# A change to a kernel

A Trainium2 kernel in raw Bass. Each change is traced through the code before it is run; then its result is given, and at the end why.

## The inputs

From the reference program:

~~~python
kernel_name = 'mk_xattn_seq_d1_seqx_r4_fa4a87'
_drawn_inputs = setup_inputs
def setup_inputs(seed: int=0):
    np.random.seed(seed)
    _w = jnp.asarray
    def _rec_inputs():
        import jax
        import jax.numpy as jnp
        _rk = jax.random.key(seed)
        x = -0.000125 + 0.9999 * jax.random.normal(jax.random.fold_in(_rk, 1), (16, 128, 1024), jnp.float32)
        _lenS = 128 - jax.random.randint(jax.random.fold_in(_rk, 7), (16,), 0, max(1, 128 // 4) + 1, jnp.int32)
        _lenS2 = 128 - jax.random.randint(jax.random.fold_in(_rk, 8), (16,), 0, max(1, 128 // 4) + 1, jnp.int32)
        _ctx_4096P = jax.random.normal(jax.random.fold_in(_rk, 11), (16, 16, 1024), jnp.float32)
        _ctx_4096c = jax.random.dirichlet(jax.random.fold_in(_rk, 511), 0.3 * jnp.ones((16,), jnp.float32), (16, 128))
        _ctx_4096t = jnp.einsum('bsk,bkd->bsd', _ctx_4096c, _ctx_4096P)
        _ctx_4096t = _ctx_4096t * jax.lax.rsqrt(jnp.mean(jnp.square(_ctx_4096t)) + 1e-12) * 0.953939
        ctx_4096 = -1.52775e-05 + 0.999936 * (_ctx_4096t + 0.3 * jax.random.normal(jax.random.fold_in(_rk, 611), (16, 128, 1024), jnp.float32))
        return (x, ctx_4096)
    x, ctx_4096 = _rec_inputs()
    def _L0_xattn_setup():
        import jax, jax.numpy as jnp
        import numpy as np
        B, C, N, H = (16, 128, 1024, 8)
        key = jax.random.key(seed)
        ks = jax.random.split(key, 10)
        s = 0.02
        return {'rgb_emb': jax.random.normal(ks[0], (B, C, N), jnp.float32), 'geo_emb': jax.random.normal(ks[1], (B, C, N), jnp.float32), 'wq_rgb': jax.random.normal(ks[2], (C, C), jnp.float32) * s, 'wk_rgb': jax.random.normal(ks[3], (C, C), jnp.float32) * s, 'wv_rgb': jax.random.normal(ks[4], (C, C), jnp.float32) * s, 'wq_point': jax.random.normal(ks[5], (C, C), jnp.float32) * s, 'wk_point': jax.random.normal(ks[6], (C, C), jnp.float32) * s, 'wv_point': jax.random.normal(ks[7], (C, C), jnp.float32) * s, 'proj_r2p': jax.random.normal(ks[8], (C, C), jnp.float32) * s, 'proj_p2r': jax.random.normal(ks[9], (C, C), jnp.float32) * s}
    _L0_xattn_all = _L0_xattn_setup()
    _L0_xattn_in = {k: v for k, v in _L0_xattn_all.items() if k in ('wq_rgb', 'wk_rgb', 'wv_rgb', 'wq_point', 'wk_point', 'wv_point', 'proj_r2p', 'proj_p2r')}
    del _L0_xattn_all
    return {'x': x, 'ctx_4096': ctx_4096, 'L0_xattn_wq_rgb': _L0_xattn_in['wq_rgb'], 'L0_xattn_wk_rgb': _L0_xattn_in['wk_rgb'], 'L0_xattn_wv_rgb': _L0_xattn_in['wv_rgb'], 'L0_xattn_wq_point': _L0_xattn_in['wq_point'], 'L0_xattn_wk_point': _L0_xattn_in['wk_point'], 'L0_xattn_wv_point': _L0_xattn_in['wv_point'], 'L0_xattn_proj_r2p': _L0_xattn_in['proj_r2p'], 'L0_xattn_proj_p2r': _L0_xattn_in['proj_p2r']}
def setup_inputs(seed=0):
    import zlib
    import numpy as np
    out = dict(_drawn_inputs(seed))
    spreads = {}
    factors = {'L0_xattn_wq_rgb': 8.0,
     'L0_xattn_wk_rgb': 8.0,
     'L0_xattn_wv_rgb': 5.733,
     'L0_xattn_wq_point': 8.0,
     'L0_xattn_wk_point': 8.0,
     'L0_xattn_wv_point': 6.041,
     'L0_xattn_proj_r2p': 5.559,
     'L0_xattn_proj_p2r': 5.836}
    for name, (base, spread) in spreads.items():
        noise = np.random.default_rng([zlib.crc32(name.encode()), seed]).standard_normal(out[name].shape)
        drawn = base * np.exp(spread * noise) if base else spread * noise
        out[name] = jnp.asarray(drawn.astype(out[name].dtype))
    for name, factor in factors.items():
        out[name] = (out[name] * factor).astype(out[name].dtype)
    return out
~~~

## The kernel

This version passes the check below.

~~~python
from contextlib import ExitStack
import concourse.bass as bass
from concourse import mybir
F32 = mybir.dt.float32
F32R = mybir.dt.float32r
ALU = mybir.AluOpType
ACT = mybir.ActivationFunctionType
P = 128
HEADS = 8
TILE = 128
BANK = 512
QUAD = 32
RAW_SLOTS = 6
SPLIT_SLOTS = 3
OUT_SLOTS = 5
PAIRS = 2
OFF_HEAD = -3.0e38
WARM = 42
WQR, WKR, WKP, WQP, PP, PR, WVP, WVR = range(8)
VECTOR_PAIRS = ((5, 6), (8, 9), (11, 12), (14, 15))
def bass_cross_channel_attention(nc: bass.Bass, x, ctx, weights, out):
    B, C, N = x.shape
    D = C // HEADS
    SCALE = float(D) ** -0.5
    HALF = N // 2
    TILES = N // TILE
    QUADS = P // QUAD
    on_vector = [b for pair in VECTOR_PAIRS for b in pair]
    on_tensor = [b for b in range(B) if b not in on_vector]
    assert C == P and HALF == BANK and B == 16 and on_tensor[0] == 0
    with ExitStack() as stack:
        def sb(name, shape, dt=F32):
            return stack.enter_context(nc.sbuf_tensor(name, shape, dt))
        def psum(name, shape):
            return stack.enter_context(nc.psum_tensor(name, shape, F32))
        def sem(name):
            return stack.enter_context(nc.semaphore(name))
        xz = sb("xz", [P, PAIRS, 2, N])
        gz = sb("gz", [P, PAIRS, 2, N])
        xt = sb("xt", [P, 2, N])
        gt = sb("gt", [P, 2, N])
        x_raw = sb("x_raw", [P, RAW_SLOTS, N])
        g_raw = sb("g_raw", [P, RAW_SLOTS, N])
        x_hi = sb("x_hi", [P, SPLIT_SLOTS, N], F32R)
        x_lo = sb("x_lo", [P, SPLIT_SLOTS, N], F32R)
        g_hi = sb("g_hi", [P, SPLIT_SLOTS, N], F32R)
        g_lo = sb("g_lo", [P, SPLIT_SLOTS, N], F32R)
        out_sb = sb("out_sb", [P, OUT_SLOTS, N])
        gram_hi = sb("gram_hi", [P, P], F32R)
        gram_lo = sb("gram_lo", [P, P], F32R)
        uv = sb("uv", [P, 2, P])
        scores = sb("scores", [P, 2, P])
        min_neg = sb("min_neg", [P, 2])
        expd = sb("expd", [P, 2, P])
        row_sum = sb("row_sum", [P, 2])
        row_inv = sb("row_inv", [P, 2])
        probs = sb("probs", [P, 2, P])
        y_sb = sb("y_sb", [P, 2, P])
        t_hi = sb("t_hi", [P, 2, 2, P], F32R)
        t_lo = sb("t_lo", [P, 2, 2, P], F32R)
        w_sb = sb("w_sb", [P, 8, P])
        wu_hi = sb("wu_hi", [P, 2, P], F32R)
        wu_lo = sb("wu_lo", [P, 2, P], F32R)
        warm = sb("warm", [P, P], mybir.dt.bfloat16)
        ident2 = sb("ident2", [P, 2, P])
        head_mask = sb("head_mask", [P, P])
        out_ps = psum("out_ps", [P, N])
        xt_ps = psum("xt_ps", [P, BANK])
        gt_ps = psum("gt_ps", [P, BANK])
        gram_bank = psum("gram_bank", [P, BANK])
        uv_bank = psum("uv_bank", [P, BANK])
        sy_bank = psum("sy_bank", [P, BANK])
        t_bank = psum("t_bank", [P, BANK])
        gram_ps = gram_bank[:, 0:P]
        uv_ps = uv_bank[:, 0:2 * P]
        s_ps = sy_bank[:, 0:2 * P]
        y_ps = sy_bank[:, 2 * P:4 * P]
        t_ps = t_bank[:, 0:2 * P]
        x_first = sem("x_first")
        g_first = sem("g_first")
        xz_loaded = [sem(f"xz_loaded{s}") for s in range(PAIRS)]
        gz_loaded = [sem(f"gz_loaded{s}") for s in range(PAIRS)]
        x_loaded = [sem(f"x_loaded{s}") for s in range(RAW_SLOTS)]
        g_loaded = [sem(f"g_loaded{s}") for s in range(RAW_SLOTS)]
        out_stored = [sem(f"out_stored{s}") for s in range(OUT_SLOTS)]
        last_stored = [sem(f"last_stored{half}") for half in range(2)]
        w_loaded = sem("w_loaded")
        wu_loaded = sem("wu_loaded")
        warm_ready = sem("warm_ready")
        wu_hi_ready = sem("wu_hi_ready")
        wu_lo_ready = sem("wu_lo_ready")
        ident_ready = sem("ident_ready")
        mask_ready = sem("mask_ready")
        xt_done = sem("xt_done")
        gt_done = sem("gt_done")
        xt_copied = sem("xt_copied")
        xt_turned = sem("xt_turned")
        gt_ready = sem("gt_ready")
        gram_done = sem("gram_done")
        gram_hi_ready = sem("gram_hi_ready")
        gram_lo_ready = sem("gram_lo_ready")
        uv_done = sem("uv_done")
        uv_copied = sem("uv_copied")
        s_done = sem("s_done")
        s_masked = sem("s_masked")
        exp_done = sem("exp_done")
        inv_done = sem("inv_done")
        probs_ready = sem("probs_ready")
        y_done = sem("y_done")
        y_copied = sem("y_copied")
        t_done = sem("t_done")
        t_summed = sem("t_summed")
        t_hi_ready = sem("t_hi_ready")
        t_lo_ready = sem("t_lo_ready")
        x_hi_ready = sem("x_hi_ready")
        g_hi_ready = sem("g_hi_ready")
        x_lo_ready = sem("x_lo_ready")
        g_lo_ready = sem("g_lo_ready")
        half_done = sem("half_done")
        half_copied = sem("half_copied")
        x_turn = x.rearrange("b (a k) (q m) -> q k (b a) m", a=QUADS, q=QUADS)
        g_turn = ctx.rearrange("b (a k) (q m) -> q k (b a) m", a=QUADS, q=QUADS)
        def load_turned(eng, src, dst, loaded, pair, quads):
            first = VECTOR_PAIRS[pair][0]
            for q in quads:
                into = dst[q * QUAD:(q + 1) * QUAD, pair % PAIRS, :, :]
                eng.dma_start(into.rearrange("p e (a m) -> p (e a) m", a=QUADS),
                              src[q][:, QUADS * first:QUADS * (first + 2), :]).then_inc(loaded[pair % PAIRS], 16)
        def pair_turned(eng, pair):
            eng.wait_ge(xt_turned, 4 * pair + 4)
            eng.wait_ge(gt_ready, 2 * VECTOR_PAIRS[pair][1] + 2)
        def x_turned_half(eng, b, half):
            if b in on_vector:
                eng.wait_ge(xt_turned, 2 * on_vector.index(b) + 1 + half)
            else:
                eng.wait_ge(xt_copied, 2 * on_tensor.index(b) + 1 + half)
        issued_in = {2 + 2 * pair if pair < PAIRS else VECTOR_PAIRS[pair - PAIRS][1] + 1: pair
                     for pair in range(len(VECTOR_PAIRS))}
        first, second = slice(0, HALF), slice(HALF, N)
        def plain_loaded(eng, b, loaded):
            eng.wait_ge(loaded[b % RAW_SLOTS], 16 * (b // RAW_SLOTS) + 16)
        block = stack.enter_context(nc.Block())
        @block.gpsimd
        def _(pool):
            nc.gpsimd.memset(ident2[:, :, :], 0.0).then_inc(ident_ready, 1)
            pool.wait_ge(ident_ready, 1)
            nc.gpsimd.affine_select(out=ident2[:, :, :], in_=ident2[:, :, :], compare_op=ALU.not_equal, fill=1.0,
                                    base=0, pattern=[[0, 2], [-1, P]], channel_multiplier=1).then_inc(ident_ready, 1)
            nc.gpsimd.memset(head_mask[:, :], 0.0).then_inc(mask_ready, 1)
            pool.wait_ge(mask_ready, 1)
            mask = head_mask[:, :].rearrange("p (h d) -> p h d", h=HEADS)
            nc.gpsimd.affine_select(out=mask, in_=mask, compare_op=ALU.is_ge, fill=OFF_HEAD, base=0,
                                    pattern=[[-D, HEADS], [0, D]], channel_multiplier=1).then_inc(mask_ready, 1)
            pool.wait_ge(mask_ready, 2)
            nc.gpsimd.affine_select(out=mask, in_=mask, compare_op=ALU.is_ge, fill=OFF_HEAD, base=D - 1,
                                    pattern=[[D, HEADS], [0, D]], channel_multiplier=-1).then_inc(mask_ready, 1)
            for b in range(B):
                raw_slot, slot = b % RAW_SLOTS, b % SPLIT_SLOTS
                if b >= SPLIT_SLOTS:
                    pool.wait_ge(half_done, 2 * (b - SPLIT_SLOTS) + 2)
                pool.wait_ge(x_hi_ready, b + 1)
                nc.gpsimd.tensor_tensor(x_lo[:, slot, :], x_raw[:, raw_slot, :], x_hi[:, slot, :].bitcast(F32),
                                        ALU.subtract).then_inc(x_lo_ready, 1)
                pool.wait_ge(g_hi_ready, b + 1)
                nc.gpsimd.tensor_tensor(g_lo[:, slot, :], g_raw[:, raw_slot, :], g_hi[:, slot, :].bitcast(F32),
                                        ALU.subtract).then_inc(g_lo_ready, 1)
        @block.sync
        def _(sp):
            def load_plain(b):
                slot = b % RAW_SLOTS
                sp.dma_start(x_raw[:, slot, :], x[b]).then_inc(x_loaded[slot], 16)
                sp.dma_start(g_raw[:, slot, :], ctx[b]).then_inc(g_loaded[slot], 16)
            def store(b):
                sp.wait_ge(half_copied, 2 * b + 2)
                sp.dma_start(out[b], out_sb[:, b % OUT_SLOTS, :]).then_inc(out_stored[b % OUT_SLOTS], 16)
            sp.dma_start(x_raw[:, 0, first], x[0][:, first]).then_inc(x_first, 16)
            sp.dma_start(x_raw[:, 0, second], x[0][:, second]).then_inc(x_loaded[0], 16)
            load_plain(1)
            sp.dma_start(w_sb[:, WQR:WKR + 1, :], weights[:, WQR:WKR + 1, :]).then_inc(wu_loaded, 16)
            load_plain(2)
            sp.dma_start(w_sb[:, WKP:, :], weights[:, WKP:, :]).then_inc(w_loaded, 16)
            load_plain(3)
            load_plain(4)
            for i in range(2, B + 4):
                for b in range(5, B):
                    if i == max(2, b - 1 if b in on_vector else b - 3):
                        if b >= RAW_SLOTS:
                            sp.wait_ge(x_lo_ready, b - RAW_SLOTS + 1)
                            sp.wait_ge(g_lo_ready, b - RAW_SLOTS + 1)
                        load_plain(b)
                x_pair, g_pair = issued_in.get(i), issued_in.get(i - 1)
                if x_pair is not None:
                    if x_pair >= PAIRS:
                        pair_turned(sp, x_pair - PAIRS)
                    load_turned(sp, x_turn, xz, xz_loaded, x_pair, (0, 1))
                if g_pair is not None:
                    load_turned(sp, g_turn, gz, gz_loaded, g_pair, (0, 1))
                if i >= 5:
                    store(i - 5)
            for half in range(2):
                sp.wait_ge(half_copied, 2 * B - 1 + half)
                cols = slice(half * HALF, (half + 1) * HALF)
                sp.dma_start(out[B - 1][:, cols], out_sb[:, (B - 1) % OUT_SLOTS, cols]).then_inc(last_stored[half], 16)
            for s in range(OUT_SLOTS):
                sp.wait_ge(out_stored[s], 16 * len(range(s, B - 1, OUT_SLOTS)))
            for half in range(2):
                sp.wait_ge(last_stored[half], 16)
        @block.tensor
        def _(pe):
            def turn(b, half, raw, first_loaded, loaded, ps, done):
                if b == 0 and half == 0:
                    pe.wait_ge(first_loaded, 16)
                else:
                    plain_loaded(pe, b, loaded)
                for t in range(TILES // 2):
                    cols = slice(half * HALF + t * TILE, half * HALF + (t + 1) * TILE)
                    last = nc.tensor.transpose(ps[:, t * TILE:(t + 1) * TILE], raw[:, b % RAW_SLOTS, cols],
                                               ident2[:, 0, :])
                last.then_inc(done, 1)
            def turn_half(b, half):
                n = on_tensor.index(b)
                if n or half:
                    pe.wait_ge(xt_copied, 2 * n + half)
                turn(b, half, x_raw, x_first, x_loaded, xt_ps, xt_done)
                if n or half:
                    pe.wait_ge(gt_ready, 2 * b + 1 if half else 2 * on_tensor[n - 1] + 2)
                turn(b, half, g_raw, g_first, g_loaded, gt_ps, gt_done)
            def gram_half(b, half):
                x_turned_half(pe, b, half)
                pe.wait_ge(gt_ready, 2 * b + 1 + half)
                if half == 0 and b >= 1:
                    pe.wait_ge(gram_lo_ready, b)
                for t in range(half * TILES // 2, (half + 1) * TILES // 2):
                    cols = slice(t * TILE, (t + 1) * TILE)
                    last = nc.tensor.matmul(gram_ps, xt[:, b % 2, cols], gt[:, b % 2, cols], start=(t == 0),
                                            stop=(t == TILES - 1))
                if half == 1:
                    last.then_inc(gram_done, 1)
            def last_parts(b, half, first=0, end=6):
                slot = b % SPLIT_SLOTS
                cols = slice(half * HALF, (half + 1) * HALF)
                parts = [(t_hi, 0, x_hi), (t_hi, 1, g_hi), (t_hi, 0, x_lo), (t_hi, 1, g_lo), (t_lo, 0, x_hi), (t_lo, 1, g_hi)]
                if half == 0:
                    pe.wait_ge(t_hi_ready, b + 1)
                if first == 0 and b >= 1:
                    pe.wait_ge(half_copied, 2 * (b - 1) + 1 + half)
                for n in range(first, end):
                    w, which, moving = parts[n]
                    if half == 0 and n == 2:
                        pe.wait_ge(x_lo_ready, b + 1)
                        pe.wait_ge(g_lo_ready, b + 1)
                    if half == 0 and n == 4:
                        pe.wait_ge(t_lo_ready, b + 1)
                    last = nc.tensor.matmul(out_ps[:, cols], w[:, b % 2, which, :], moving[:, slot, cols], start=(n == 0),
                                            stop=(n == len(parts) - 1))
                if end == len(parts):
                    last.then_inc(half_done, 1)
            def uv_product(s):
                pe.wait_ge(gram_lo_ready, s + 1)
                if s == 0:
                    pe.wait_ge(wu_lo_ready, 1)
                else:
                    pe.wait_ge(uv_copied, s)
                nc.tensor.matmul(uv_ps, gram_hi[:, :], wu_hi[:, :, :], start=True, stop=False)
                nc.tensor.matmul(uv_ps, gram_hi[:, :], wu_lo[:, :, :], start=False, stop=False)
                nc.tensor.matmul(uv_ps, gram_lo[:, :], wu_hi[:, :, :], start=False, stop=True).then_inc(uv_done, 1)
            def y_product(y):
                if y >= 1:
                    pe.wait_ge(y_copied, y)
                pe.wait_ge(probs_ready, y + 1)
                for a, wv in enumerate((WVP, WVR)):
                    last = nc.tensor.matmul(y_ps[:, a * P:(a + 1) * P], probs[:, a, :], w_sb[:, wv, :],
                                            start=True, stop=True)
                last.then_inc(y_done, 1)
            pe.wait_ge(warm_ready, 1)
            for _ in range(WARM):
                nc.tensor.matmul(out_ps[:, 0:P], warm[:, :], warm[:, :], start=True, stop=True)
            pe.wait_ge(ident_ready, 2)
            for i in range(B + 4):
                g, s, y, l = i - 1, i - 2, i - 3, i - 4
                if l >= 0:
                    if l != B - 2:
                        last_parts(l, 0)
                    if l < B - 3 or l == B - 1:
                        last_parts(l, 1)
                if 0 <= s < B and l >= 0:
                    uv_product(s)
                if i in on_tensor:
                    turn_half(i, 0)
                if 0 <= s < B and l < 0:
                    uv_product(s)
                if 0 <= y < B and i not in on_tensor:
                    y_product(y)
                if i == B + 2:
                    last_parts(B - 2, 1, 0, 3)
                if 0 <= g < B:
                    gram_half(g, 0)
                if 0 <= y < B and i in on_tensor:
                    y_product(y)
                if i in on_tensor:
                    turn_half(i, 1)
                if 0 <= y < B:
                    pe.wait_ge(y_copied, y + 1)
                    if y >= 1:
                        pe.wait_ge(t_lo_ready, y)
                    nc.tensor.matmul(t_ps[:, 0:P], y_sb[:, 1, :], w_sb[:, PR, :], start=True, stop=True)
                    nc.tensor.matmul(t_ps[:, P:2 * P], y_sb[:, 0, :], w_sb[:, PP, :], start=True,
                                     stop=True).then_inc(t_done, 1)
                if i == B + 2:
                    last_parts(B - 2, 1, 3, 6)
                if 0 <= g < B:
                    gram_half(g, 1)
                if 0 <= s < B:
                    pe.wait_ge(uv_copied, s + 1)
                    if s == 0:
                        pe.wait_ge(w_loaded, 16)
                    else:
                        pe.wait_ge(s_masked, 2 * s)
                    nc.tensor.matmul(s_ps[:, 0:P], uv[:, 0, :], w_sb[:, WKP, :], start=True, stop=True)
                    nc.tensor.matmul(s_ps[:, P:2 * P], w_sb[:, WQP, :], uv[:, 1, :], start=True,
                                     stop=True).then_inc(s_done, 1)
                if i == B + 1:
                    last_parts(B - 3, 1)
                    last_parts(B - 2, 0)
        @block.scalar
        def _(act):
            def split_hi(b, raw, loaded, hi, hi_ready):
                plain_loaded(act, b, loaded)
                if b == 0:
                    act.wait_ge(x_first, 16)
                    act.wait_ge(g_first, 16)
                if b >= SPLIT_SLOTS:
                    act.wait_ge(half_done, 2 * (b - SPLIT_SLOTS) + 2)
                nc.scalar.copy(hi[:, b % SPLIT_SLOTS, :], raw[:, b % RAW_SLOTS, :]).then_inc(hi_ready, 1)
            def evacuate(b, half):
                act.wait_ge(half_done, 2 * b + 1 + half)
                if half == 0 and b >= OUT_SLOTS:
                    act.wait_ge(out_stored[b % OUT_SLOTS], 16 * (b // OUT_SLOTS))
                cols = slice(half * HALF, (half + 1) * HALF)
                nc.scalar.copy(out_sb[:, b % OUT_SLOTS, cols], out_ps[:, cols]).then_inc(half_copied, 1)
            def copy_xt(b, half):
                act.wait_ge(xt_done, 2 * on_tensor.index(b) + 1 + half)
                if b >= 2:
                    act.wait_ge(gram_done, b - 1)
                nc.scalar.copy(xt[:, b % 2, half * HALF:(half + 1) * HALF], xt_ps[:, :]).then_inc(xt_copied, 1)
            nc.scalar.dma_start(g_raw[:, 0, first], ctx[0][:, first]).then_inc(g_first, 16)
            nc.scalar.dma_start(g_raw[:, 0, second], ctx[0][:, second]).then_inc(g_loaded[0], 16)
            for i in range(B + 4):
                s, y, l = i - 2, i - 3, i - 4
                x_pair, g_pair = issued_in.get(i), issued_in.get(i - 1)
                if 0 <= s < B:
                    act.wait_ge(gram_done, s + 1)
                    if s >= 1:
                        act.wait_ge(uv_done, s)
                    nc.scalar.copy(gram_hi[:, :], gram_ps).then_inc(gram_hi_ready, 1)
                if 0 <= y < B:
                    if y >= 1:
                        act.wait_ge(probs_ready, y)
                    for a in range(2):
                        act.wait_ge(s_masked, 2 * y + 1 + a)
                        nc.scalar.activation(expd[:, a, :], scores[:, a, :], ACT.Exp,
                                             bias=min_neg[:, a:a + 1], scale=-1.0,
                                             accum_out=row_sum[:, a:a + 1]).then_inc(exp_done, 1)
                if 0 <= s < B:
                    split_hi(s, x_raw, x_loaded, x_hi, x_hi_ready)
                if x_pair is not None:
                    if x_pair >= PAIRS:
                        pair_turned(act, x_pair - PAIRS)
                    load_turned(act, x_turn, xz, xz_loaded, x_pair, (2,))
                if g_pair is not None:
                    load_turned(act, g_turn, gz, gz_loaded, g_pair, (2,))
                if l >= 0:
                    evacuate(l, 0)
                if l >= 0 and l not in (B - 3, B - 2):
                    evacuate(l, 1)
                if 0 <= s < B:
                    act.wait_ge(uv_done, s + 1)
                    if s >= 1:
                        act.wait_ge(s_done, s)
                    nc.scalar.copy(uv[:, :, :], uv_ps.rearrange("p (a c) -> p a c", a=2)).then_inc(uv_copied, 1)
                if i in on_tensor:
                    copy_xt(i, 0)
                if 0 <= s < B:
                    split_hi(s, g_raw, g_loaded, g_hi, g_hi_ready)
                if x_pair is not None:
                    load_turned(act, x_turn, xz, xz_loaded, x_pair, (3,))
                if g_pair is not None:
                    load_turned(act, g_turn, gz, gz_loaded, g_pair, (3,))
                if i in on_tensor:
                    copy_xt(i, 1)
                if 0 <= y < B:
                    act.wait_ge(t_summed, y + 1)
                    if y >= 2:
                        act.wait_ge(half_done, 2 * y - 2)
                    nc.scalar.copy(t_hi[:, y % 2, :, :], t_ps.rearrange("p (a c) -> p a c", a=2)).then_inc(t_hi_ready, 1)
                if l in (B - 3, B - 2):
                    evacuate(l, 1)
                if i == 1:
                    act.wait_ge(wu_loaded, 16)
                    nc.scalar.copy(wu_hi[:, :, :], w_sb[:, WQR:WKR + 1, :]).then_inc(wu_hi_ready, 1)
        @block.vector
        def _(dve):
            def turn_half(b, half, src, loaded, dst, turned):
                n = on_vector.index(b)
                pair, at = n // 2, n % 2
                dve.wait_ge(loaded[pair % PAIRS], 64 * (pair // PAIRS) + 64)
                dve.wait_ge(gram_done, b - 1)
                blocks = src[:, pair % PAIRS, at, :].rearrange("p (a j i) -> p j a i", a=QUADS, i=QUAD)
                first = half * TILES // 2
                cols = slice(half * HALF, (half + 1) * HALF)
                nc.vector.transpose(dst[:, b % 2, cols].rearrange("p (j a k) -> p j a k", a=QUADS, k=QUAD),
                                    blocks[:, first:first + TILES // 2, :, :]).then_inc(turned, 1)
            def copy_gt(b, half):
                dve.wait_ge(gt_done, 2 * on_tensor.index(b) + 1 + half)
                if b >= 2:
                    dve.wait_ge(gram_done, b - 1)
                nc.vector.tensor_copy(gt[:, b % 2, half * HALF:(half + 1) * HALF], gt_ps[:, :]).then_inc(gt_ready, 1)
            nc.vector.memset(warm[:, :], 0.0).then_inc(warm_ready, 1)
            dve.wait_ge(ident_ready, 2)
            dve.wait_ge(mask_ready, 3)
            t_both = t_ps.rearrange("p (a c) -> p a c", a=2)
            for i in range(B + 3):
                g, y = i - 2, i - 3
                small_on = 0 <= y < B
                if small_on:
                    dve.wait_ge(s_done, y + 1)
                    for a in range(2):
                        nc.vector.tensor_tensor_reduce(out=scores[:, a, :], in0=s_ps[:, a * P:(a + 1) * P],
                                                       in1=head_mask[:, :], scale=-SCALE, scalar=3.0e38, op0=ALU.add,
                                                       op1=ALU.min, accum_out=min_neg[:, a:a + 1]).then_inc(s_masked, 1)
                if i == 2:
                    dve.wait_ge(wu_hi_ready, 1)
                    nc.vector.tensor_tensor(wu_lo[:, :, :], w_sb[:, WQR:WKR + 1, :], wu_hi[:, :, :].bitcast(F32),
                                            ALU.subtract).then_inc(wu_lo_ready, 1)
                if 0 <= g < B:
                    dve.wait_ge(gram_hi_ready, g + 1)
                    if g >= 1:
                        dve.wait_ge(uv_done, g)
                    nc.vector.tensor_tensor(gram_lo[:, :], gram_ps, gram_hi[:, :].bitcast(F32),
                                            ALU.subtract).then_inc(gram_lo_ready, 1)
                if i in on_vector:
                    turn_half(i, 0, xz, xz_loaded, xt, xt_turned)
                if small_on:
                    dve.wait_ge(exp_done, 2 * y + 2)
                    nc.vector.reciprocal(row_inv[:, :], row_sum[:, :]).then_inc(inv_done, 1)
                    dve.wait_ge(inv_done, y + 1)
                    if y >= 1:
                        dve.wait_ge(y_done, y)
                    nc.vector.tensor_tensor(probs[:, :, :], expd[:, :, :],
                                            row_inv[:, :].unsqueeze(2).to_broadcast([P, 2, P]),
                                            ALU.mult).then_inc(probs_ready, 1)
                if i in on_vector:
                    turn_half(i, 0, gz, gz_loaded, gt, gt_ready)
                    turn_half(i, 1, xz, xz_loaded, xt, xt_turned)
                if i in on_tensor:
                    copy_gt(i, 0)
                if small_on:
                    dve.wait_ge(y_done, y + 1)
                    if y >= 1:
                        dve.wait_ge(t_done, y)
                    nc.vector.tensor_copy(y_sb[:, :, :], y_ps.rearrange("p (a c) -> p a c", a=2)).then_inc(y_copied, 1)
                if i in on_vector:
                    turn_half(i, 1, gz, gz_loaded, gt, gt_ready)
                if small_on:
                    dve.wait_ge(t_done, y + 1)
                    nc.vector.tensor_tensor(t_both, t_both, ident2[:, :, :], ALU.add).then_inc(t_summed, 1)
                if i in on_tensor:
                    copy_gt(i, 1)
                if small_on:
                    dve.wait_ge(t_hi_ready, y + 1)
                    if y >= 2:
                        dve.wait_ge(half_done, 2 * y - 2)
                    nc.vector.tensor_tensor(t_lo[:, y % 2, :, :], t_both, t_hi[:, y % 2, :, :].bitcast(F32),
                                            ALU.subtract).then_inc(t_lo_ready, 1)
def kernel(**inputs):
    import numpy as _np
    import concourse.bacc as _bacc
    from concourse import mybir as _mybir
    from concourse.bass_utils import run_bass_kernel_spmd as _run
    w = {name[len("L0_xattn_"):]: _np.asarray(a) for name, a in inputs.items() if name.startswith("L0_xattn_")}
    packed = [w["wq_rgb"].T, w["wk_rgb"].T, w["wk_point"].T, w["wq_point"].T, w["proj_p2r"].T, w["proj_r2p"].T,
              w["wv_point"], w["wv_rgb"]]
    arrays = {
        "in_x_dram": _np.ascontiguousarray(inputs["x"]),
        "in_ctx_dram": _np.ascontiguousarray(inputs["ctx_4096"]),
        "in_weights_dram": _np.ascontiguousarray(_np.stack(packed, axis=1)),
    }
    nc = _bacc.Bacc("TRN2", target_bir_lowering=False, num_devices=1)
    args = [nc.dram_tensor(name, a.shape, _mybir.dt.from_np(a.dtype), kind="ExternalInput").ap()
            for name, a in arrays.items()]
    out = nc.dram_tensor("out_0_dram", arrays["in_x_dram"].shape, _mybir.dt.float32, kind="ExternalOutput").ap()
    bass_cross_channel_attention(nc, *args, out)
    r = _run(nc, [arrays], core_ids=[0])
    return r.results[0]["out_0_dram"]
~~~

## The check

Each version is built for the chip and then run in the instruction-level simulator with its race detector on. The run must end, and the outputs must be finite and agree with the reference within bounds. A version can fail by a data race, a semaphore race, a deadlock, NaN or inf, wrong values, a read of memory that it has not written, or a refusal by the build. The simulator fills memory that was never written with NaN and refuses most reads of bytes that still belong to an earlier tile. The race detector takes semaphore waits and drains, with what follows from them, as order. Queue order serves between TensorE's matmuls and transposes, except in the row-tile case below; on another engine it does not order a compute instruction's write after an earlier compute instruction's read, whatever the distance. It also counts as data races, when nothing orders them, two engines on one PSUM bank and 32-partition quadrant, reads included; two matmuls from different row tiles of one tiling mode into one bank and quadrant; and two Pool instructions in which different Q7 cores both read or both write the same 16 partitions, the cores being counted from each operand's start partition. A wait on an engine's compute instruction covers its earlier compute instructions. Most reads of SBUF or PSUM bytes last written under another tensor's name are refused, padding included.

## Change 1, to the kernel above

~~~diff
--- before.py
+++ after.py
@@ -15,7 +15,7 @@
 OUT_SLOTS = 5
 PAIRS = 2
 OFF_HEAD = -3.0e38
-WARM = 42
+WARM = 36
 WQR, WKR, WKP, WQP, PP, PR, WVP, WVR = range(8)
 VECTOR_PAIRS = ((5, 6), (8, 9), (11, 12), (14, 15))
 def bass_cross_channel_attention(nc: bass.Bass, x, ctx, weights, out):
@@ -74,6 +74,7 @@
         gram_ps = gram_bank[:, 0:P]
         uv_ps = uv_bank[:, 0:2 * P]
         s_ps = sy_bank[:, 0:2 * P]
+        last_s_ps = xt_ps[:, 0:2 * P]
         y_ps = sy_bank[:, 2 * P:4 * P]
         t_ps = t_bank[:, 0:2 * P]
         x_first = sem("x_first")
@@ -83,7 +84,7 @@
         x_loaded = [sem(f"x_loaded{s}") for s in range(RAW_SLOTS)]
         g_loaded = [sem(f"g_loaded{s}") for s in range(RAW_SLOTS)]
         out_stored = [sem(f"out_stored{s}") for s in range(OUT_SLOTS)]
-        last_stored = [sem(f"last_stored{half}") for half in range(2)]
+        last_stored = [sem(f"last_stored{part}") for part in range(3)]
         w_loaded = sem("w_loaded")
         wu_loaded = sem("wu_loaded")
         warm_ready = sem("warm_ready")
@@ -118,6 +119,8 @@
         g_lo_ready = sem("g_lo_ready")
         half_done = sem("half_done")
         half_copied = sem("half_copied")
+        quarter_done = sem("quarter_done")
+        quarter_copied = sem("quarter_copied")
         x_turn = x.rearrange("b (a k) (q m) -> q k (b a) m", a=QUADS, q=QUADS)
         g_turn = ctx.rearrange("b (a k) (q m) -> q k (b a) m", a=QUADS, q=QUADS)
         def load_turned(eng, src, dst, loaded, pair, quads):
@@ -137,6 +140,7 @@
         issued_in = {2 + 2 * pair if pair < PAIRS else VECTOR_PAIRS[pair - PAIRS][1] + 1: pair
                      for pair in range(len(VECTOR_PAIRS))}
         first, second = slice(0, HALF), slice(HALF, N)
+        third, fourth = slice(HALF, HALF + HALF // 2), slice(HALF + HALF // 2, N)
         def plain_loaded(eng, b, loaded):
             eng.wait_ge(loaded[b % RAW_SLOTS], 16 * (b // RAW_SLOTS) + 16)
         block = stack.enter_context(nc.Block())
@@ -197,14 +201,17 @@
                     load_turned(sp, g_turn, gz, gz_loaded, g_pair, (0, 1))
                 if i >= 5:
                     store(i - 5)
-            for half in range(2):
-                sp.wait_ge(half_copied, 2 * B - 1 + half)
-                cols = slice(half * HALF, (half + 1) * HALF)
-                sp.dma_start(out[B - 1][:, cols], out_sb[:, (B - 1) % OUT_SLOTS, cols]).then_inc(last_stored[half], 16)
+            last_slot = (B - 1) % OUT_SLOTS
+            sp.wait_ge(half_copied, 2 * B - 1)
+            sp.dma_start(out[B - 1][:, first], out_sb[:, last_slot, first]).then_inc(last_stored[0], 16)
+            sp.wait_ge(quarter_copied, 1)
+            sp.dma_start(out[B - 1][:, third], out_sb[:, last_slot, third]).then_inc(last_stored[1], 16)
+            sp.wait_ge(quarter_copied, 2)
+            sp.dma_start(out[B - 1][:, fourth], out_sb[:, last_slot, fourth]).then_inc(last_stored[2], 16)
             for s in range(OUT_SLOTS):
                 sp.wait_ge(out_stored[s], 16 * len(range(s, B - 1, OUT_SLOTS)))
-            for half in range(2):
-                sp.wait_ge(last_stored[half], 16)
+            for part in range(3):
+                sp.wait_ge(last_stored[part], 16)
         @block.tensor
         def _(pe):
             def turn(b, half, raw, first_loaded, loaded, ps, done):
@@ -236,15 +243,15 @@
                                             stop=(t == TILES - 1))
                 if half == 1:
                     last.then_inc(gram_done, 1)
-            def last_parts(b, half, first=0, end=6):
+            def last_product(b, half, start=0, end=6):
                 slot = b % SPLIT_SLOTS
                 cols = slice(half * HALF, (half + 1) * HALF)
                 parts = [(t_hi, 0, x_hi), (t_hi, 1, g_hi), (t_hi, 0, x_lo), (t_hi, 1, g_lo), (t_lo, 0, x_hi), (t_lo, 1, g_hi)]
-                if half == 0:
+                if half == 0 and start == 0:
                     pe.wait_ge(t_hi_ready, b + 1)
-                if first == 0 and b >= 1:
+                if start == 0 and b >= 1:
                     pe.wait_ge(half_copied, 2 * (b - 1) + 1 + half)
-                for n in range(first, end):
+                for n in range(start, end):
                     w, which, moving = parts[n]
                     if half == 0 and n == 2:
                         pe.wait_ge(x_lo_ready, b + 1)
@@ -255,6 +262,14 @@
                                             stop=(n == len(parts) - 1))
                 if end == len(parts):
                     last.then_inc(half_done, 1)
+            def last_quarter(cols, ps):
+                b = B - 1
+                slot = b % SPLIT_SLOTS
+                parts = [(t_hi, 0, x_hi), (t_hi, 1, g_hi), (t_hi, 0, x_lo), (t_hi, 1, g_lo), (t_lo, 0, x_hi), (t_lo, 1, g_hi)]
+                for n, (w, which, moving) in enumerate(parts):
+                    last = nc.tensor.matmul(ps, w[:, b % 2, which, :], moving[:, slot, cols], start=(n == 0),
+                                            stop=(n == len(parts) - 1))
+                last.then_inc(quarter_done, 1)
             def uv_product(s):
                 pe.wait_ge(gram_lo_ready, s + 1)
                 if s == 0:
@@ -276,52 +291,66 @@
             for _ in range(WARM):
                 nc.tensor.matmul(out_ps[:, 0:P], warm[:, :], warm[:, :], start=True, stop=True)
             pe.wait_ge(ident_ready, 2)
-            for i in range(B + 4):
+            def t_product(y):
+                pe.wait_ge(y_copied, y + 1)
+                if y >= 1:
+                    pe.wait_ge(t_lo_ready, y)
+                nc.tensor.matmul(t_ps[:, 0:P], y_sb[:, 1, :], w_sb[:, PR, :], start=True, stop=True)
+                nc.tensor.matmul(t_ps[:, P:2 * P], y_sb[:, 0, :], w_sb[:, PP, :], start=True,
+                                 stop=True).then_inc(t_done, 1)
+            def s_product(s, ps):
+                pe.wait_ge(uv_copied, s + 1)
+                if s == 0:
+                    pe.wait_ge(w_loaded, 16)
+                else:
+                    pe.wait_ge(s_masked, 2 * s)
+                nc.tensor.matmul(ps[:, 0:P], uv[:, 0, :], w_sb[:, WKP, :], start=True, stop=True)
+                nc.tensor.matmul(ps[:, P:2 * P], w_sb[:, WQP, :], uv[:, 1, :], start=True,
+                                 stop=True).then_inc(s_done, 1)
+            for i in range(B + 1):
                 g, s, y, l = i - 1, i - 2, i - 3, i - 4
                 if l >= 0:
-                    if l != B - 2:
-                        last_parts(l, 0)
-                    if l < B - 3 or l == B - 1:
-                        last_parts(l, 1)
-                if 0 <= s < B and l >= 0:
+                    last_product(l, 0)
+                    if l != B - 4:
+                        last_product(l, 1)
                     uv_product(s)
                 if i in on_tensor:
                     turn_half(i, 0)
-                if 0 <= s < B and l < 0:
+                if s >= 0 and l < 0:
                     uv_product(s)
-                if 0 <= y < B and i not in on_tensor:
+                if y >= 0 and i not in on_tensor:
                     y_product(y)
-                if i == B + 2:
-                    last_parts(B - 2, 1, 0, 3)
-                if 0 <= g < B:
+                if g >= 0:
                     gram_half(g, 0)
-                if 0 <= y < B and i in on_tensor:
+                if y >= 0 and i in on_tensor:
                     y_product(y)
                 if i in on_tensor:
                     turn_half(i, 1)
-                if 0 <= y < B:
-                    pe.wait_ge(y_copied, y + 1)
-                    if y >= 1:
-                        pe.wait_ge(t_lo_ready, y)
-                    nc.tensor.matmul(t_ps[:, 0:P], y_sb[:, 1, :], w_sb[:, PR, :], start=True, stop=True)
-                    nc.tensor.matmul(t_ps[:, P:2 * P], y_sb[:, 0, :], w_sb[:, PP, :], start=True,
-                                     stop=True).then_inc(t_done, 1)
-                if i == B + 2:
-                    last_parts(B - 2, 1, 3, 6)
-                if 0 <= g < B:
+                if y >= 0:
+                    t_product(y)
+                if g >= 0:
                     gram_half(g, 1)
-                if 0 <= s < B:
-                    pe.wait_ge(uv_copied, s + 1)
-                    if s == 0:
-                        pe.wait_ge(w_loaded, 16)
-                    else:
-                        pe.wait_ge(s_masked, 2 * s)
-                    nc.tensor.matmul(s_ps[:, 0:P], uv[:, 0, :], w_sb[:, WKP, :], start=True, stop=True)
-                    nc.tensor.matmul(s_ps[:, P:2 * P], w_sb[:, WQP, :], uv[:, 1, :], start=True,
-                                     stop=True).then_inc(s_done, 1)
-                if i == B + 1:
-                    last_parts(B - 3, 1)
-                    last_parts(B - 2, 0)
+                if s >= 0:
+                    s_product(s, s_ps)
+            last_product(B - 4, 1)
+            uv_product(B - 1)
+            last_product(B - 3, 0, 0, 3)
+            y_product(B - 2)
+            pe.wait_ge(xt_copied, 2 * len(on_tensor))
+            s_product(B - 1, last_s_ps)
+            last_product(B - 3, 0, 3, 6)
+            t_product(B - 2)
+            last_product(B - 3, 1)
+            y_product(B - 1)
+            last_product(B - 2, 0, 0, 3)
+            t_product(B - 1)
+            last_product(B - 2, 0, 3, 6)
+            last_product(B - 2, 1)
+            last_product(B - 1, 0)
+            pe.wait_ge(half_copied, 2 * B - 2)
+            last_quarter(third, out_ps[:, third])
+            pe.wait_ge(gt_ready, 2 * on_tensor[-1] + 2)
+            last_quarter(fourth, gt_ps[:, 0:HALF // 2])
         @block.scalar
         def _(act):
             def split_hi(b, raw, loaded, hi, hi_ready):
@@ -345,23 +374,36 @@
                 nc.scalar.copy(xt[:, b % 2, half * HALF:(half + 1) * HALF], xt_ps[:, :]).then_inc(xt_copied, 1)
             nc.scalar.dma_start(g_raw[:, 0, first], ctx[0][:, first]).then_inc(g_first, 16)
             nc.scalar.dma_start(g_raw[:, 0, second], ctx[0][:, second]).then_inc(g_loaded[0], 16)
-            for i in range(B + 4):
+            def gram_high(s):
+                act.wait_ge(gram_done, s + 1)
+                if s >= 1:
+                    act.wait_ge(uv_done, s)
+                nc.scalar.copy(gram_hi[:, :], gram_ps).then_inc(gram_hi_ready, 1)
+            def exponents(y):
+                if y >= 1:
+                    act.wait_ge(probs_ready, y)
+                for a in range(2):
+                    act.wait_ge(s_masked, 2 * y + 1 + a)
+                    nc.scalar.activation(expd[:, a, :], scores[:, a, :], ACT.Exp, bias=min_neg[:, a:a + 1], scale=-1.0,
+                                         accum_out=row_sum[:, a:a + 1]).then_inc(exp_done, 1)
+            def copy_uv(s):
+                act.wait_ge(uv_done, s + 1)
+                if s >= 1:
+                    act.wait_ge(s_done, s)
+                nc.scalar.copy(uv[:, :, :], uv_ps.rearrange("p (a c) -> p a c", a=2)).then_inc(uv_copied, 1)
+            def t_high(y):
+                act.wait_ge(t_summed, y + 1)
+                if y >= 2:
+                    act.wait_ge(half_done, 2 * y - 2)
+                nc.scalar.copy(t_hi[:, y % 2, :, :], t_ps.rearrange("p (a c) -> p a c", a=2)).then_inc(t_hi_ready, 1)
+            for i in range(B + 1):
                 s, y, l = i - 2, i - 3, i - 4
                 x_pair, g_pair = issued_in.get(i), issued_in.get(i - 1)
-                if 0 <= s < B:
-                    act.wait_ge(gram_done, s + 1)
-                    if s >= 1:
-                        act.wait_ge(uv_done, s)
-                    nc.scalar.copy(gram_hi[:, :], gram_ps).then_inc(gram_hi_ready, 1)
-                if 0 <= y < B:
-                    if y >= 1:
-                        act.wait_ge(probs_ready, y)
-                    for a in range(2):
-                        act.wait_ge(s_masked, 2 * y + 1 + a)
-                        nc.scalar.activation(expd[:, a, :], scores[:, a, :], ACT.Exp,
-                                             bias=min_neg[:, a:a + 1], scale=-1.0,
-                                             accum_out=row_sum[:, a:a + 1]).then_inc(exp_done, 1)
-                if 0 <= s < B:
+                if s >= 0:
+                    gram_high(s)
+                if y >= 0:
+                    exponents(y)
+                if s >= 0:
                     split_hi(s, x_raw, x_loaded, x_hi, x_hi_ready)
                 if x_pair is not None:
                     if x_pair >= PAIRS:
@@ -371,16 +413,13 @@
                     load_turned(act, g_turn, gz, gz_loaded, g_pair, (2,))
                 if l >= 0:
                     evacuate(l, 0)
-                if l >= 0 and l not in (B - 3, B - 2):
+                if l >= 0 and l != B - 4:
                     evacuate(l, 1)
-                if 0 <= s < B:
-                    act.wait_ge(uv_done, s + 1)
-                    if s >= 1:
-                        act.wait_ge(s_done, s)
-                    nc.scalar.copy(uv[:, :, :], uv_ps.rearrange("p (a c) -> p a c", a=2)).then_inc(uv_copied, 1)
+                if s >= 0:
+                    copy_uv(s)
                 if i in on_tensor:
                     copy_xt(i, 0)
-                if 0 <= s < B:
+                if s >= 0:
                     split_hi(s, g_raw, g_loaded, g_hi, g_hi_ready)
                 if x_pair is not None:
                     load_turned(act, x_turn, xz, xz_loaded, x_pair, (3,))
@@ -388,16 +427,28 @@
                     load_turned(act, g_turn, gz, gz_loaded, g_pair, (3,))
                 if i in on_tensor:
                     copy_xt(i, 1)
-                if 0 <= y < B:
-                    act.wait_ge(t_summed, y + 1)
-                    if y >= 2:
-                        act.wait_ge(half_done, 2 * y - 2)
-                    nc.scalar.copy(t_hi[:, y % 2, :, :], t_ps.rearrange("p (a c) -> p a c", a=2)).then_inc(t_hi_ready, 1)
-                if l in (B - 3, B - 2):
-                    evacuate(l, 1)
+                if y >= 0:
+                    t_high(y)
                 if i == 1:
                     act.wait_ge(wu_loaded, 16)
                     nc.scalar.copy(wu_hi[:, :, :], w_sb[:, WQR:WKR + 1, :]).then_inc(wu_hi_ready, 1)
+            gram_high(B - 1)
+            exponents(B - 2)
+            copy_uv(B - 1)
+            evacuate(B - 4, 1)
+            split_hi(B - 1, x_raw, x_loaded, x_hi, x_hi_ready)
+            evacuate(B - 3, 0)
+            exponents(B - 1)
+            t_high(B - 2)
+            split_hi(B - 1, g_raw, g_loaded, g_hi, g_hi_ready)
+            evacuate(B - 3, 1)
+            evacuate(B - 2, 0)
+            t_high(B - 1)
+            evacuate(B - 2, 1)
+            evacuate(B - 1, 0)
+            for quarter, (cols, ps) in enumerate(((third, out_ps[:, third]), (fourth, gt_ps[:, 0:HALF // 2]))):
+                act.wait_ge(quarter_done, quarter + 1)
+                nc.scalar.copy(out_sb[:, (B - 1) % OUT_SLOTS, cols], ps).then_inc(quarter_copied, 1)
         @block.vector
         def _(dve):
             def turn_half(b, half, src, loaded, dst, turned):
@@ -419,59 +470,81 @@
             dve.wait_ge(ident_ready, 2)
             dve.wait_ge(mask_ready, 3)
             t_both = t_ps.rearrange("p (a c) -> p a c", a=2)
-            for i in range(B + 3):
+            def mask_scores(y, ps):
+                dve.wait_ge(s_done, y + 1)
+                for a in range(2):
+                    nc.vector.tensor_tensor_reduce(out=scores[:, a, :], in0=ps[:, a * P:(a + 1) * P],
+                                                   in1=head_mask[:, :], scale=-SCALE, scalar=3.0e38, op0=ALU.add,
+                                                   op1=ALU.min, accum_out=min_neg[:, a:a + 1]).then_inc(s_masked, 1)
+            def gram_low(g):
+                dve.wait_ge(gram_hi_ready, g + 1)
+                if g >= 1:
+                    dve.wait_ge(uv_done, g)
+                nc.vector.tensor_tensor(gram_lo[:, :], gram_ps, gram_hi[:, :].bitcast(F32),
+                                        ALU.subtract).then_inc(gram_lo_ready, 1)
+            def normalise(y):
+                dve.wait_ge(exp_done, 2 * y + 2)
+                nc.vector.reciprocal(row_inv[:, :], row_sum[:, :]).then_inc(inv_done, 1)
+                dve.wait_ge(inv_done, y + 1)
+                if y >= 1:
+                    dve.wait_ge(y_done, y)
+                nc.vector.tensor_tensor(probs[:, :, :], expd[:, :, :],
+                                        row_inv[:, :].unsqueeze(2).to_broadcast([P, 2, P]),
+                                        ALU.mult).then_inc(probs_ready, 1)
+            def copy_y(y):
+                dve.wait_ge(y_done, y + 1)
+                if y >= 1:
+                    dve.wait_ge(t_done, y)
+                nc.vector.tensor_copy(y_sb[:, :, :], y_ps.rearrange("p (a c) -> p a c", a=2)).then_inc(y_copied, 1)
+            def sum_t(y):
+                dve.wait_ge(t_done, y + 1)
+                nc.vector.tensor_tensor(t_both, t_both, ident2[:, :, :], ALU.add).then_inc(t_summed, 1)
+            def t_low(y):
+                dve.wait_ge(t_hi_ready, y + 1)
+                if y >= 2:
+                    dve.wait_ge(half_done, 2 * y - 2)
+                nc.vector.tensor_tensor(t_lo[:, y % 2, :, :], t_both, t_hi[:, y % 2, :, :].bitcast(F32),
+                                        ALU.subtract).then_inc(t_lo_ready, 1)
+            for i in range(B + 1):
                 g, y = i - 2, i - 3
-                small_on = 0 <= y < B
-                if small_on:
-                    dve.wait_ge(s_done, y + 1)
-                    for a in range(2):
-                        nc.vector.tensor_tensor_reduce(out=scores[:, a, :], in0=s_ps[:, a * P:(a + 1) * P],
-                                                       in1=head_mask[:, :], scale=-SCALE, scalar=3.0e38, op0=ALU.add,
-                                                       op1=ALU.min, accum_out=min_neg[:, a:a + 1]).then_inc(s_masked, 1)
+                if y >= 0:
+                    mask_scores(y, s_ps)
                 if i == 2:
                     dve.wait_ge(wu_hi_ready, 1)
                     nc.vector.tensor_tensor(wu_lo[:, :, :], w_sb[:, WQR:WKR + 1, :], wu_hi[:, :, :].bitcast(F32),
                                             ALU.subtract).then_inc(wu_lo_ready, 1)
-                if 0 <= g < B:
-                    dve.wait_ge(gram_hi_ready, g + 1)
-                    if g >= 1:
-                        dve.wait_ge(uv_done, g)
-                    nc.vector.tensor_tensor(gram_lo[:, :], gram_ps, gram_hi[:, :].bitcast(F32),
-                                            ALU.subtract).then_inc(gram_lo_ready, 1)
+                if g >= 0:
+                    gram_low(g)
                 if i in on_vector:
                     turn_half(i, 0, xz, xz_loaded, xt, xt_turned)
-                if small_on:
-                    dve.wait_ge(exp_done, 2 * y + 2)
-                    nc.vector.reciprocal(row_inv[:, :], row_sum[:, :]).then_inc(inv_done, 1)
-                    dve.wait_ge(inv_done, y + 1)
-                    if y >= 1:
-                        dve.wait_ge(y_done, y)
-                    nc.vector.tensor_tensor(probs[:, :, :], expd[:, :, :],
-                                            row_inv[:, :].unsqueeze(2).to_broadcast([P, 2, P]),
-                                            ALU.mult).then_inc(probs_ready, 1)
+                if y >= 0:
+                    normalise(y)
                 if i in on_vector:
                     turn_half(i, 0, gz, gz_loaded, gt, gt_ready)
                     turn_half(i, 1, xz, xz_loaded, xt, xt_turned)
                 if i in on_tensor:
                     copy_gt(i, 0)
-                if small_on:
-                    dve.wait_ge(y_done, y + 1)
-                    if y >= 1:
-                        dve.wait_ge(t_done, y)
-                    nc.vector.tensor_copy(y_sb[:, :, :], y_ps.rearrange("p (a c) -> p a c", a=2)).then_inc(y_copied, 1)
+                if y >= 0:
+                    copy_y(y)
                 if i in on_vector:
                     turn_half(i, 1, gz, gz_loaded, gt, gt_ready)
-                if small_on:
-                    dve.wait_ge(t_done, y + 1)
-                    nc.vector.tensor_tensor(t_both, t_both, ident2[:, :, :], ALU.add).then_inc(t_summed, 1)
+                if y >= 0:
+                    sum_t(y)
                 if i in on_tensor:
                     copy_gt(i, 1)
-                if small_on:
-                    dve.wait_ge(t_hi_ready, y + 1)
-                    if y >= 2:
-                        dve.wait_ge(half_done, 2 * y - 2)
-                    nc.vector.tensor_tensor(t_lo[:, y % 2, :, :], t_both, t_hi[:, y % 2, :, :].bitcast(F32),
-                                            ALU.subtract).then_inc(t_lo_ready, 1)
+                if y >= 0:
+                    t_low(y)
+            gram_low(B - 1)
+            mask_scores(B - 2, s_ps)
+            normalise(B - 2)
+            copy_y(B - 2)
+            mask_scores(B - 1, last_s_ps)
+            sum_t(B - 2)
+            normalise(B - 1)
+            t_low(B - 2)
+            copy_y(B - 1)
+            sum_t(B - 1)
+            t_low(B - 1)
 def kernel(**inputs):
     import numpy as _np
     import concourse.bacc as _bacc
~~~

### Trace

1. The diff, hunk by hunk.
- `WARM` goes from 42 to 36: bf16 matmuls into `out_ps[:, 0:P]`.
- `last_s_ps = xt_ps[:, 0:2 * P]` is a new view of the `xt_ps` bank.
- `last_stored` grows to 3; `quarter_done`, `quarter_copied`, and slices `third` (512:768) and `fourth` (768:1024) are new.
- SP: the last output row leaves in three DMAs.
- PE: `last_parts` becomes `last_product` with `start`; `last_quarter` is new; the loop ends at i=16 and a hand-written tail follows.
- ACT and DVE: bodies become helpers, loops end at i=16, tails follow.

2. Names and trips. B=16, `on_tensor` = 0,1,2,3,4,7,10,13. For i up to 16: g reaches 15, s 14, y 13, l 12. Left for the tails: s=15, y=14 and 15, and the products (12,1) through 15. All appear once in each tail. In `sp`, `first` and `third` come from the enclosing function, since nothing in `sp` assigns them; inside `last_product` the old parameter name is gone. `for quarter, (cols, ps)` assigns `cols` in ACT's body, but `evacuate` has its own local.

3. First and middle trips. At i=2, s=0, l=-2: PE runs `turn_half(2, 0)`, then `uv_product(0)` under `s >= 0 and l < 0`, as before. At i=4, l=0: both halves of product 0, then `uv_product(2)`. At i=10: products of 6, `uv_product(8)`, `turn_half(10, 0)`, gram 9, `y_product(7)`. The order inside the loop is the old one. WARM only shortens a same-engine run that every later write to `out_ps` follows.

4. `half_done` count. The loop ends after (12,0) with 25, since (12,1) is skipped by `l != B - 4`. The tail gives (12,1)=26, (13,0)=27, (13,1)=28, (14,0)=29, (14,1)=30, (15,0)=31. ACT evacuates in that same order, so `half_copied` takes the same numbers. SP's `2 * B - 1` = 31 is (15,0), and `store(14)` waits 30. Both match.

5. Is out_ps overwritten before it is copied? (13,0) waits `half_copied` 25, (13,1) 26, (14,0) 27, (14,1) 28, (15,0) 29. The third quarter writes bank 1 of `out_ps` after `half_copied` 30, which is (14,1). ACT's read of (15,0) is in the other bank. Closed by `pe.wait_ge(half_copied, 2 * B - 2)`.

6. The split groups. (13,0) parts 0-2 stay open while `y_product(14)` writes `sy_bank` and `s_product(15)` writes `xt_ps`; (14,0) stays open while `t_product(15)` writes `t_bank`. By the Trainium skill's PSUM page, a start clears written-bits only in its own bank and quadrants, so the open sums keep theirs. The second piece of (13,0) begins at n=3, meets the `t_lo_ready` wait at n=4, and increments at its end.

7. The borrowed banks. Does `last_s_ps` meet a reader of `xt_ps`? The last is `copy_xt(13, 1)`, the 16th `xt_copied`; PE waits `2 * len(on_tensor)` = 16. `mask_scores(15, last_s_ps)` waits `s_done` 16. For `gt_ps`, the last reader is `copy_gt(13, 1)`, which raises `gt_ready` to 28, and the wait is `2 * 13 + 2` = 28; all DVE increments of it come in order of b. ACT reads `gt_ps[:, 0:256]` after `quarter_done` 2. During the third-quarter copy from `out_ps` bank 1, PE writes only `gt_ps`. Widths are 256 on both sides.

8. `sy_bank`. `mask_scores(14, s_ps)` reads it on DVE. `y_product(14)` waits `probs_ready` 15, issued by `normalise(14)` after that mask, and a wait on an engine's compute instruction covers its earlier compute instructions. `y_product(15)` waits `y_copied` 15 and `probs_ready` 16. Scores 15 go elsewhere, so they may overlap `copy_y(14)` without a conflict.

9. Small buffers rewritten.
- `scores`, `min_neg`: `mask_scores(15)` comes after `normalise(14)`, which waited `exp_done` 30, so ACT's reads of 14 are over.
- `expd`, `row_sum`: `exponents(15)` waits `probs_ready` 15.
- `row_inv`: the reciprocal of 15 overwrites what the multiply of 14 read on the same engine, where queue order does not serve. Between them `copy_y(14)` waits `y_done` 15, and PE had waited `probs_ready` 15, so the order is carried by semaphores.
- `probs`: `y_done` 15. `y_sb`: `copy_y(15)` waits `t_done` 15.
- `uv`: `copy_uv(15)` waits `s_done` 15. `gram_hi`: `uv_done` 15, which implies `gram_lo_ready` 15 as well.

10. `t_bank` and slots. `t_product(14)` waits `t_lo_ready` 14; `t_product(15)` waits 15. ACT reads between `t_summed` and `t_hi_ready`, and `t_low` waits the latter. `t_high(14)` and `t_low(14)` rewrite slot 0, last used by product 12: wait `half_done` 26, exactly (12,1). For 15 it is 28, (13,1). `split_hi(15)` and Pool rewrite split slot 0 after `half_done` 26. The quarters have no operand waits of their own, but they follow `last_product(15, 0)` on PE, which waited `t_hi_ready`, `x_lo_ready`, `g_lo_ready` and `t_lo_ready` at 16.

11. Does the tail lock?
- ACT `gram_high(15)` needs `gram_done` 16, from PE i=16. DVE `gram_low(15)` and `mask_scores(14)` follow; the latter needs `s_done` 15, the end of PE i=16.
- `exponents(14)` follows. PE (12,1) needs `half_copied` 24, already there; `uv_product(15)` follows; ACT `copy_uv(15)`, `evacuate(12, 1)`, then the x split.
- PE (13,0) first part needs `half_copied` 25. `y_product(14)` needs `normalise(14)`, free. `s_product(15)` needs `uv_copied` 16, free. (13,0) finishes, so `evacuate(13, 0)` runs.
- DVE `copy_y(14)`, `mask_scores(15)`; ACT `exponents(15)`. PE `t_product(14)` needs `y_copied` 15; DVE `sum_t(14)`; ACT `t_high(14)`.
- DVE `normalise(15)`, `t_low(14)`; PE (13,1) on `half_copied` 26, then `y_product(15)`; DVE `copy_y(15)`.
- PE (14,0) first part needs `t_hi_ready` 15 and `half_copied` 27, both given, and x/g low parts of 14, which need only the splits at ACT i=16. `t_product(15)`, `sum_t(15)`.
- ACT g split of 15, `evacuate(13, 1)`, `evacuate(14, 0)` on 29, `t_high(15)`; DVE `t_low(15)`. PE (14,1), (15,0), quarters; ACT follows.
No cycle appears.

12. Output slots. `evacuate(15, 0)` waits `out_stored[0]` at 48 (rows 0, 5, 10); the quarters write the same slot later on ACT. `evacuate(13, 0)` waits 32 on slot 3, filled by `store(3)` and `store(8)`. SP sends columns 0:512 at `half_copied` 31, then 512:768 and 768:1024 at `quarter_copied` 1 and 2; both increments are ACT's, in order. Each DMA has its own completion semaphore, waited at 16.

13. Weighing. No fault was found: counts, banks, values and ordering close. Every new operand is legal: PE writes PSUM, DVE and ACT read it, with one PSUM tensor input per DVE instruction. The riskiest new access is `s_product(B - 1, last_s_ps)` in the transpose bank, closed by `pe.wait_ge(xt_copied, 2 * len(on_tensor))`. Next is the fourth quarter in `gt_ps`, closed by `pe.wait_ge(gt_ready, 2 * on_tensor[-1] + 2)`. The forecast is a pass.

Verdict before the run: it passes the check (chance of passing: 93 in 100).

### Result

The version passed the check. It also gave the right result on a Trainium2 chip.

## Why change 1 passed

A near version failed with a data race:

~~~text
PsumBankConflict: PSUM bank conflict (core 0): Activation READ(out_ps) and the earlier PE WRITE(out_ps) both use PSUM bank 1, partitions 0-31, and nothing orders them: the earlier instruction is PE instruction #634 and engine Activation is only synchronized with PE instructions through #628.
Prior Instruction I-1263 :  PE Matmult out=[dt.float32@out_ps_set+768:[[1024, 128], [1, 256]]] in=[dt.float32r@g_hi_set+768:[[3072, 128], [1, 256]], dt.float32r@t_lo_set+384:[[512, 128], [1, 128]]] start_tensor_calc=False stop_tensor_calc=True tile_size=(128, 128) tile_position=(0, 0)  update:S[quarter_done]++1
[cut]
~~~

From that version to this one:

~~~diff
--- before.py
+++ after.py
@@ -263,11 +263,10 @@
                 if end == len(parts):
                     last.then_inc(half_done, 1)
-            def last_quarter(cols):
+            def last_quarter(cols, ps):
                 b = B - 1
                 slot = b % SPLIT_SLOTS
                 parts = [(t_hi, 0, x_hi), (t_hi, 1, g_hi), (t_hi, 0, x_lo), (t_hi, 1, g_lo), (t_lo, 0, x_hi), (t_lo, 1, g_hi)]
-                pe.wait_ge(half_copied, 2 * b)
                 for n, (w, which, moving) in enumerate(parts):
-                    last = nc.tensor.matmul(out_ps[:, cols], w[:, b % 2, which, :], moving[:, slot, cols], start=(n == 0),
+                    last = nc.tensor.matmul(ps, w[:, b % 2, which, :], moving[:, slot, cols], start=(n == 0),
                                             stop=(n == len(parts) - 1))
                 last.then_inc(quarter_done, 1)
@@ -349,6 +348,8 @@
             last_product(B - 2, 1)
             last_product(B - 1, 0)
-            last_quarter(third)
-            last_quarter(fourth)
+            pe.wait_ge(half_copied, 2 * B - 2)
+            last_quarter(third, out_ps[:, third])
+            pe.wait_ge(gt_ready, 2 * on_tensor[-1] + 2)
+            last_quarter(fourth, gt_ps[:, 0:HALF // 2])
         @block.scalar
         def _(act):
@@ -446,7 +447,7 @@
             evacuate(B - 2, 1)
             evacuate(B - 1, 0)
-            for quarter, cols in enumerate((third, fourth)):
+            for quarter, (cols, ps) in enumerate(((third, out_ps[:, third]), (fourth, gt_ps[:, 0:HALF // 2]))):
                 act.wait_ge(quarter_done, quarter + 1)
-                nc.scalar.copy(out_sb[:, (B - 1) % OUT_SLOTS, cols], out_ps[:, cols]).then_inc(quarter_copied, 1)
+                nc.scalar.copy(out_sb[:, (B - 1) % OUT_SLOTS, cols], ps).then_inc(quarter_copied, 1)
         @block.vector
         def _(dve):
~~~

The weak place is the split of the last half into two quarters, where Activation copies one while TensorE writes the next. Columns 512:768 and 768:1024 of `out_ps` share bank 1. The PSUM page and the stated check both count a read and a write by two engines in one bank and 32-partition quadrant as a conflict, even at disjoint columns.

In the near version `last_quarter(fourth)` wrote `out_ps` from column 768. Activation had waited only for `quarter_done` 1, and the message says it was synchronized through PE #628. The six fourth-quarter matmuls end at #634, the named write, which carries `update:S[quarter_done]++1`. The read in the message is therefore very likely the third-quarter copy.

Here `last_quarter(fourth, gt_ps[:, 0:HALF // 2])` puts that product in another bank, and the copy loop reads the same `ps`. The borrowed bank is free: its last reader is `copy_gt(13, 1)`, which brings `gt_ready` to 28, and `pe.wait_ge(gt_ready, 2 * on_tensor[-1] + 2)` waits for 28. The third quarter stays in bank 1 behind `pe.wait_ge(half_copied, 2 * B - 2)`, 30, the copy of (14,1).

The trace in hindsight. The forecast was right. Step 7 decided it: "During the third-quarter copy from `out_ps` bank 1, PE writes only `gt_ps`". The same step closed the borrowed bank at 28, recounted.

Step 3 is false in "The order inside the loop is the old one." At i=16 the old loop issued (12,1), since 12 < 13; the new one skips it and issues it first in the tail, after `s_product(14, s_ps)`. Step 4 already counts it there, so nothing else falls.

The `half_done`, `half_copied`, `xt_copied` and `out_stored` values in the other steps recount correctly. The passed check agrees with step 11, no lock, and with step 9 on `row_inv`. No step rested on left-out lines.

To carry over. When a PSUM result is split so that one engine evacuates a piece while TensorE computes the next, check that the pieces lie in different banks, since disjoint columns do not separate them. For a borrowed bank, count the wait up to its last reader.
